# A change to a kernel

A Trainium2 kernel in raw Bass. Each change is traced through the code before it is run; then its result is given, and at the end why.

## The inputs

From the reference program:

~~~python
kernel_name = 'mk_xattn_seq_d1_seqx_r2_1ab7d9'
_drawn_inputs = setup_inputs
def setup_inputs(seed: int=0):
    np.random.seed(seed)
    _w = jnp.asarray
    def _rec_inputs():
        import jax
        import jax.numpy as jnp
        _rk = jax.random.key(seed)
        x = -0.000125 + 0.9999 * jax.random.normal(jax.random.fold_in(_rk, 1), (4, 1024, 1024), jnp.float32)
        _lenS = 1024 - jax.random.randint(jax.random.fold_in(_rk, 7), (4,), 0, max(1, 1024 // 4) + 1, jnp.int32)
        _lenS2 = 2048 - jax.random.randint(jax.random.fold_in(_rk, 8), (4,), 0, max(1, 2048 // 4) + 1, jnp.int32)
        _ctx_1024P = jax.random.normal(jax.random.fold_in(_rk, 11), (4, 16, 512), jnp.float32)
        _ctx_1024c = jax.random.dirichlet(jax.random.fold_in(_rk, 511), 0.3 * jnp.ones((16,), jnp.float32), (4, 2048))
        _ctx_1024t = jnp.einsum('bsk,bkd->bsd', _ctx_1024c, _ctx_1024P)
        _ctx_1024t = _ctx_1024t * jax.lax.rsqrt(jnp.mean(jnp.square(_ctx_1024t)) + 1e-12) * 0.953939
        ctx_1024 = 4.13588e-05 + 0.999923 * (_ctx_1024t + 0.3 * jax.random.normal(jax.random.fold_in(_rk, 611), (4, 2048, 512), jnp.float32))
        return (x, ctx_1024)
    x, ctx_1024 = _rec_inputs()
    def _L0_xattn_setup():
        import jax, jax.numpy as jnp
        import numpy as np
        EPS = 1e-06
        def _rmsnorm(x, w):
            var = jnp.mean(jnp.square(x), axis=-1, keepdims=True)
            return x * jax.lax.rsqrt(var + EPS) * w
        key = jax.random.key(seed)
        ks = jax.random.split(key, 6)
        B, N, M = (4, 2048, 1024)
        d_model, memory_dim = (1024, 512)
        hidden_states = jax.random.normal(ks[0], (B, N, d_model), dtype=jnp.float32)
        memory = jax.random.normal(ks[1], (B, M, memory_dim), dtype=jnp.float32)
        W_mem = jax.random.normal(ks[2], (d_model, memory_dim), dtype=jnp.float32) / np.sqrt(memory_dim)
        W_gate = jax.random.normal(ks[3], (d_model, 2 * d_model), dtype=jnp.float32) / np.sqrt(2 * d_model)
        b_gate = jax.random.normal(ks[4], (d_model,), dtype=jnp.float32) * 0.01
        norm_w = jnp.ones((d_model,), dtype=jnp.float32)
        return {'hidden_states': hidden_states, 'memory': memory, 'W_mem': W_mem, 'W_gate': W_gate, 'b_gate': b_gate, 'norm_w': norm_w}
    _L0_xattn_all = _L0_xattn_setup()
    _L0_xattn_in = {k: v for k, v in _L0_xattn_all.items() if k in ('W_mem', 'W_gate', 'b_gate', 'norm_w')}
    del _L0_xattn_all
    return {'x': x, 'ctx_1024': ctx_1024, 'L0_xattn_W_mem': _L0_xattn_in['W_mem'], 'L0_xattn_W_gate': _L0_xattn_in['W_gate'], 'L0_xattn_b_gate': _L0_xattn_in['b_gate'], 'L0_xattn_norm_w': _L0_xattn_in['norm_w']}
def setup_inputs(seed=0):
    import zlib
    import numpy as np
    out = dict(_drawn_inputs(seed))
    spreads = {'L0_xattn_norm_w': (1.0, 0.2)}
    factors = {'L0_xattn_b_gate': 50.71}
    for name, (base, spread) in spreads.items():
        noise = np.random.default_rng([zlib.crc32(name.encode()), seed]).standard_normal(out[name].shape)
        drawn = base * np.exp(spread * noise) if base else spread * noise
        out[name] = jnp.asarray(drawn.astype(out[name].dtype))
    for name, factor in factors.items():
        out[name] = (out[name] * factor).astype(out[name].dtype)
    return out
~~~

## The kernel

This version passes the check below. Parts that the changes do not touch are left out, as marked.

~~~python
from contextlib import ExitStack
import concourse.bass as bass
from concourse import mybir
ALU = mybir.AluOpType
ACT = mybir.ActivationFunctionType
AX_X = mybir.AxisListType.X
F32 = mybir.dt.float32
F32R = mybir.dt.float32r
P = 128
NQ = 4
SQ = 32
BANK = 512
HI, LO = 0, 1
PASSES = ((HI, HI), (HI, LO), (LO, HI))
RMS_EPS = 1e-6
def build(nc, x, mem, w_mem, w_gate, b_gate, norm_w, out):
    NB, N, D = x.shape
    _, M, C = mem.shape
    ROWS = NB * N
    NBLK = ROWS // BANK
    NUNIT = ROWS // P
    NPAIR = NUNIT // 2
    UPB = N // P
    DT = D // P
# ... lines 25 to 29 left out
    CHX = D // NQ
    CHC = C // NQ
    SCALE = float(D) ** -0.5
# ... lines 33 to 41 left out
    with ExitStack() as ctx:
        def sb(name, shape, dt):
            return ctx.enter_context(nc.sbuf_tensor(name, shape, dt))
        def sem(name):
            return ctx.enter_context(nc.semaphore(name))
        KW = 256
        R1 = sb("region_t", [P, 64 * KW], F32R)
        R2 = sb("region_n", [P, 64 * KW], F32R)
        R3 = sb("region_l", [P, 20 * KW], F32R)
        F = sb("region_f", [P, 48 * KW], F32)
# ... lines 52 to 58 stand in the diff
        sum_part = sb("sum_part", [P, 4], F32)
        sq_mean = sb("sq_mean", [P, 2], F32)
        norm_eps = sb("norm_eps", [P, 1], F32)
        mean_sq = sb("mean_sq", [P, 2], F32)
        rstd = sb("rstd", [P, 2], F32)
        m_half = sb("minus_half", [P, 1], F32)
        f_tile = [F[:, 4 * KW * s:4 * KW * (s + 1)] for s in range(12)]
        f_half = [F[:, 2 * KW * s:2 * KW * (s + 1)] for s in range(24)]
        a_xt = R1[:, 32 * KW:64 * KW].rearrange("p (h t n) -> p h t n", h=2, t=DT)
        a_w = R2[:, 0:32 * KW].rearrange("p (h t c) -> p h t c", h=2, t=DT)
        a_in = F[:, 0:16 * KW]
# ... lines 70 to 87 left out
        NPROD = 7
# ... lines 89 to 101 left out
        GPB, LPB, PPB, HM = UPB, 6, UPB // 2, M // 2
        def region_of(k):
            return (R1, R2)[k % 2]
        def b_mn(b):
            return region_of(b)[:, :].rearrange("p (j h s c) -> p j h s c", j=MB, h=2, s=TPB)
        PT_AT = ((2, 4), (6, 8), (10, 12), (14, 0))
        def b_pt(part, g):
            lo = PT_AT[g][part] * KW
            return R3[:, lo:lo + 2 * KW]
        MN_RAW = (16, 24, 8, 0)
        b_in = [F[:, KW * lo:KW * (lo + 8)] for lo in MN_RAW]
# ... lines 113 to 118 stand in the diff
        def group_of(region, lo, blocks):
            return region[:, lo * KW:(lo + 2 * blocks) * KW].rearrange("p (h f) -> p h f", h=2)
        at_12 = [group_of(R3, 16, 2), group_of(R3, 2, 2)]
# ... lines 122 to 131 left out
        def atf_group(p, n):
            lo, hi = ((0, 2), (4, 8), (3, 4))[n - 1]
# ... lines 134 to 143 left out
        def raw_of(H, j):
            lo = {0: (32, 0), 1: (8, 16)}.get(H, (24 if H % 2 else 16, 32))[j]
# ... lines 146 to 158 left out
        def gemm_of(b, h, pair):
            return [gemm(b, h, k) for k in range(PPB) if pair_of(b, h, k) == pair][0]
# ... lines 161 to 180 left out
        def q_area(L):
# ... lines 182 to 186 left out
            lo = (0, 40, 24, 40, 40, 24)[l] if b == 0 else (40, 24)[l % 2]
            return F[:, KW * lo:KW * (lo + 4)], F[:, KW * (lo + 4):KW * (lo + 8)]
        def q_group(L, n):
            raw, sums = q_area(L)
            return raw[:, 0:2 * CB] if n == 1 else sums if n == 2 else raw[:, 3 * CB:4 * CB]
        def am_unit(b, i):
            return UPB * b + 2 * (PPB - 1 - i // 2) + i % 2
# ... lines 194 to 203 left out
        bank_pair = [ctx.enter_context(nc.psum_tensor(f"banks{i}", [P, 2 * BANK], F32)) for i in range(4)]
# ... lines 205 to 207 left out
        am_bank = [bank[0:2], bank[4:6]]
# ... lines 209 to 227 left out
        mt_t, mt_sum, mt_hi, mt_ready = sem("mt_t"), sem("mt_sum"), sem("mt_hi"), sem("mt_ready")
        mn_loaded = [sem(f"mn_loaded{j}") for j in range(MB)]
        mn_hi, mn_ready = sem("mn_hi"), sem("mn_ready")
        uq_loaded = [sem(f"uq_loaded{r}") for r in range(2)]
        uq_sum, uq_hi, uq_ready = sem("uq_sum"), sem("uq_hi"), sem("uq_ready")
# ... lines 233 to 244 stand in the diff
        ain_loaded, zx_loaded = sem("ain_loaded"), [sem(f"zx_loaded{r}") for r in range(2)]
        ca_t, ca_sum, ca_hi, ca_ready = sem("ca_t"), sem("ca_sum"), sem("ca_hi"), sem("ca_ready")
        gz_prod, gz_seed, gz_ev, gate_done = sem("gz_prod"), sem("gz_seed"), sem("gz_ev"), sem("gate_done")
# ... lines 248 to 258 left out
        def load_quadrants(eng, dst, src, width, signal, part=(0, 1)):
            chunk = width // NQ
            lo, hi = chunk // part[1] * part[0], chunk // part[1] * (part[0] + 1)
# ... lines 262 to 266 left out
        def transpose_blocks(dst, src, tiles, part=(0, 1)):
# ... lines 268 to 274 left out
        def g_raw(k, t):
            if k == 0:
                return a_in.rearrange("p (b t j) -> p b t j", t=DT, j=SQ)[:, :, t]
            return a_in1[t // HT][:, :, t % HT]
        def w_piece(t, n):
            src = a_wf.rearrange("p t (q c j) -> p t c q j", q=NQ, j=SQ)
            return (src[:, t, 2 * n:2 * n + 2],
                    *(a_w[:, part, t, 2 * P * n:2 * P * (n + 1)].rearrange("p (c q j) -> p c q j", q=NQ, j=SQ)
                      for part in (HI, LO)))
        def w_count(t, c):
# ... lines 285 to 291 stand in the diff
        EV_S1, EV_C11, EV_S2, EV_S4, EV_C22, EV_S3, EV_C21, EV_C12 = range(1, 9)
        NEV = 8
        W7 = {A11: 1, A12: 2, A22: 7, S4: 3, S3: 4, S2: 5, S1: 6}
# ... lines 295 to 302 left out
        def _(sp):
            for h, (lo, hi) in enumerate(LEAD):
                load_quadrants(sp, a_in, w_gate[0:BANK, D:2 * D], D, g0_loaded[h],
                               part=(lo // (hi - lo), DT // (hi - lo)))
                for q in range(NQ):
                    sp.dma_start(a_wf[SQ * q:SQ * (q + 1), lo:hi],
                                 w_mem[CHX * q + SQ * lo:CHX * q + SQ * hi, :].rearrange(
                                     "(t j) c -> j t c", j=SQ)).then_inc(w_loaded[h], 16)
                if h > 0:
                    first = 2 * ((h - 1) % 2)
                    for q in range(NQ):
                        col = D + CHX * q + SQ * 2 * (h - 1)
                        sp.dma_start(a_in1[(h - 1) // 2][SQ * q:SQ * (q + 1), :, first:first + 2],
                                     w_gate[BANK:2 * BANK, col:col + 2 * SQ].rearrange(
                                         "(b i) (t j) -> i b t j", i=SQ, j=SQ)).then_inc(g1_loaded[h - 1], 16)
            def load_half(name):
# ... lines 319 to 328 left out
                for q in range(NQ):
                    lo = CHX * q + CHX // 2 * h
# ... lines 331 to 384 left out
            def store_zx(pair, u, cols, count, signal):
                sp.wait_ge(z_ev, pair * NEV + count)
# ... lines 387 to 402 left out
            def load_raw(H, j):
                if H < HG:
                    m = HM * (H % 2) + BANK * j
                    rows = mem[H // 2, m:m + BANK, :]
                else:
                    rows = w_mem[BANK * j:BANK * (j + 1), :]
                load_quadrants(sp, raw_of(H, j), rows, C, mt_loaded[j])
            def load_mn(b, g):
                v = b_in[g].rearrange("p (s c) -> p s c", s=TPB)
                for q in range(NQ):
                    r = HM * (g // 2) + HM // NQ * q + P * (g % 2)
                    sp.dma_start(v[SQ * q:SQ * (q + 1)],
                                 mem[b, r:r + P, :].rearrange("(s i) c -> i s c", i=SQ)).then_inc(mn_loaded[g], 16)
            def load_q(L):
                unit = UPB * (L // LPB) + 2 * left_pair(L)
                sp.dma_start(q_area(L)[0].rearrange("p (u f) -> p u f", u=2),
                             q_dram[unit:unit + 2].rearrange("u p f -> p u f")).then_inc(uq_loaded[L % 2], 16)
# ... lines 420 to 429 left out
            store_zx(p, 0, slice(0, BANK), EV_C11, zx_stored[0])
            store_zx(p, 1, slice(0, D), EV_C21, zx_stored[2])
            store_zx(p, 0, slice(BANK, D), EV_C12, zx_stored[1])
            store_zx(p + 1, 0, slice(0, BANK), EV_C11, zx_stored[0])
            sp.wait_ge(z_ev, (NPAIR - 1) * NEV + EV_S4)
            load_q(1)
            store_zx(p + 1, 1, slice(0, D), EV_C21, zx_stored[2])
            store_zx(p + 1, 0, slice(BANK, D), EV_C12, zx_stored[1])
# ... lines 438 to 448 stand in the diff
                sp.dma_start(prob_dram[unit, :, HM * h:HM * (h + 1)], unit_tile(s_out[k % 2], u)
                             ).then_inc(p_stored[k % 2][u], 16)
            def load_px(b, i):
                unit, dst = am_unit(b, i), b_px(i)
                if i == 0:
                    sp.wait_ge(uq_ready, 3 * (LPB * b + 5))
                elif i == 1:
                    sp.wait_ge(uq_ready, 3 * (LPB * b + 6))
                elif i == 3:
                    for u in range(2):
                        sp.wait_ge(p_stored[0][u], 16 * (GPB * (b + 1) // 2))
                else:
                    sp.wait_ge(pt_t, (UPB * b + i - 1) * MB)
                for h in range(2):
                    G = gemm_of(b, h, PPB - 1 - i // 2)
                    sp.wait_ge(p_stored[G % 2][i % 2], 16 * (G // 2 + 1))
                    for q in range(NQ):
                        m = HM * h + HM // NQ * q
                        sp.dma_start(dst[SQ * q:SQ * (q + 1), HM * h:HM * (h + 1)].rearrange("i (b m) -> i b m", b=TPB),
                                     prob_dram[unit, :, m:m + HM // NQ].rearrange("(b i) m -> i b m", i=SQ)
                                     ).then_inc(px_loaded[i % 2][h], 16)
            def store_am(b, i):
# ... lines 471 to 477 stand in the diff
                for dst, kh, ch in ((b12, 0, 1), (b11, 0, 0), (b22, 1, 1), (b21, 1, 0)):
                    sp.dma_start(dst.rearrange("p (t n) -> p t n", t=CH),
# ... lines 480 to 491 left out
            for b in range(NB):
# ... lines 493 to 497 left out
                store_p(b, 0, 0, 0)
                sp.wait_ge(uq_ready, 3 * (L + 2))
                load_q(L + 3)
                store_p(b, 0, 0, 1)
                store_p(b, 0, 1, 0)
                store_p(b, 0, 1, 1)
# ... lines 504 to 533 stand in the diff
                store_p(b, 1, 2, 0)
                load_px(b, 1)
                store_p(b, 1, 2, 1)
                if b < NB - 1:
                    load_raw(H + 2, 0)
                store_p(b, 1, 3, 0)
                load_px(b, 2)
                store_p(b, 1, 3, 1)
                if b < NB - 1:
                    for u in range(2):
                        sp.wait_ge(p_stored[1][u], 16 * (GPB * (b + 1) // 2))
                    load_raw(H + 2, 1)
                else:
                    sp.wait_ge(mn_ready, NB * MB)
                    load_wc()
                for i in range(1, UPB):
# ... lines 550 to 555 left out
                    if i == 3:
                        if b < NB - 1:
                            sp.wait_ge(mt_t, 4 * (H + 3))
                        else:
                            for u in range(2):
                                sp.wait_ge(p_stored[1][u], 16 * (GPB * NB // 2))
                        load_raw(H + 3, 1)
                    if i == UPB - 2:
# ... lines 564 to 566 left out
                        else:
                            sp.wait_ge(am_stored, 64 * (NUNIT - UPB))
# ... lines 569 to 573 left out
            sp.wait_ge(pt_t, NUNIT * MB)
# ... lines 575 to 580 left out
            sp.wait_ge(ca_ready, NGROUP)
            load_zx(1, 1)
            def load_xres(p):
# ... lines 584 to 591 stand in the diff
                if ahead:
                    sp.wait_ge(gc_ev, p * NGEV)
                    load_zx(p + 1, 1 - par)
# ... lines 595 to 608 left out
            for n, h in enumerate((1, 0)):
                sp.wait_ge(out_ready, NUNIT + n)
# ... lines 611 to 616 left out
        def _(pool):
# ... lines 618 to 620 left out
            def w_sums(H, *ids):
                b11, b21, b12, b22, t1, t2, t3, t4 = w_blocks(H)
                for n in ids:
                    if n == 1:
                        if H == HG:
                            pool.wait_ge(wc_loaded, 16 * 4)
                        else:
                            pool.wait_ge(mt_t, 4 * (w_turn(H) + 1))
                        a, b, dst = b12, b11, t1
                    elif n == 2:
                        pool.wait_ge(mt_sum, 4 * H + 1)
                        a, b, dst = b22, t1, t2
                    elif n == 3:
                        a, b, dst = b22, b12, t3
                    else:
                        pool.wait_ge(mt_sum, 4 * H + 3)
                        pool.wait_ge(mt_ready, NPROD * H + 1)
                        a, b, dst = b21, t2, t4
                    nc.gpsimd.tensor_tensor(dst, a, b, ALU.subtract).then_inc(mt_sum, 1)
            def q_sums(L):
                raw, sums = q_area(L)
# ... lines 642 to 646 left out
                nc.gpsimd.tensor_tensor(s1, a21, a22, ALU.add).then_inc(uq_sum, 1)
                nc.gpsimd.tensor_tensor(s3, a11, a21, ALU.subtract).then_inc(uq_sum, 1)
                pool.wait_ge(uq_sum, 4 * L + 1)
                nc.gpsimd.tensor_tensor(s2, s1, a11, ALU.subtract).then_inc(uq_sum, 1)
                pool.wait_ge(uq_sum, 4 * L + 3)
                nc.gpsimd.tensor_tensor(s4, a12, s2, ALU.subtract).then_inc(uq_sum, 1)
# ... lines 653 to 658 left out
            w_sums(0, 1, 2)
# ... lines 660 to 662 left out
            for b in range(NB):
                H, L = 2 * b, LPB * b
                if b == 0:
                    q_sums(1)
# ... lines 667 to 673 stand in the diff
                    q_lo(L, 3)
# ... lines 675 to 683 stand in the diff
                w_sums(H + 2, 1, 2, 3, 4)
                if b < NB - 1:
                    q_sums(L + 6)
                    q_lo(L + 6, 1, 2)
                    q_sums(L + 7)
                else:
                    w_sums(H + 3, 4)
# ... lines 691 to 704 left out
            def last_root(u, first, second):
                a, b = (sum_part[:, 2 * u + h:2 * u + h + 1] for h in (u, 1 - u))
                pool.wait_ge(sq_done, NUNIT - 2 + first)
                nc.gpsimd.tensor_tensor(mean_sq[:, u:u + 1], a, norm_eps[:], ALU.add).then_inc(var_done, 1)
                pool.wait_ge(sq_done, NUNIT - 2 + second)
                pool.wait_ge(var_done, NUNIT - 2 + 2 * u + 1)
                nc.gpsimd.tensor_tensor(mean_sq[:, u:u + 1], mean_sq[:, u:u + 1], b, ALU.add).then_inc(var_done, 1)
                pool.wait_ge(var_done, NUNIT - 2 + 2 * u + 2)
# ... lines 713 to 717 left out
        def _(act):
# ... lines 719 to 722 left out
            def split_tile(k, t):
                act.wait_ge(g_tile_t[k], t + 1)
                nc.scalar.copy((a_xt, a_xt1)[k][:, HI, t, :], g_slot(k, t)).then_inc(g_tile_hi[k], 1)
# ... lines 726 to 738 left out
            def w7_split(i, src):
                nc.scalar.copy(z_w[i][:, HI], quarter(src)).then_inc(w7_hi, 1)
            for h, (lo, hi) in enumerate(LEAD):
                for t in range(lo, hi):
                    split_tile(0, t)
                act.wait_ge(w_loaded[h], 16 * NQ)
# ... lines 745 to 809 left out
            def w_hi_of(H, *ids):
                for n in ids:
# ... lines 812 to 819 left out
                    elif H == 1:
                        act.wait_ge(z_prod, LAST_PAIR + NPROD)
                    elif H % 2 == 0:
                        act.wait_ge(s_prod[n], GPB * (H // 2))
# ... lines 824 to 827 left out
            def q_hi(L, *ids):
                b, l = divmod(L, LPB)
                for n in ids:
                    if n == 1:
                        act.wait_ge(uq_loaded[L % 2], 16 * (L // 2 + 1))
                    elif n == 2:
                        act.wait_ge(uq_sum, 4 * (L + 1))
                    last_use = s_prod[(4, 5, 7)[n - 1]]
                    if b == 0 and l < 2:
                        act.wait_ge(z_prod, LAST_PAIR + ((2, 4, 4), (5, 5, 5))[l][n - 1])
                    elif l == 0:
                        if n < 3:
                            act.wait_ge(last_use, GPB * b)
                        else:
                            act.wait_ge(av_done, UPB * b * MB)
                    elif l == 1:
                        act.wait_ge(av_done, UPB * b * MB - (3, 1, 0)[n - 1])
                    elif l == 2 and n == 2 and b > 0:
                        act.wait_ge(av_done, UPB * b * MB)
                    else:
                        act.wait_ge(last_use, GPB * b + (0, 0, 1, 2, 5, 6)[l])
                    nc.scalar.copy(left_group(L, n)[:, HI], q_group(L, n)).then_inc(uq_hi, 1)
            def mn_hi_of(b, g):
                act.wait_ge(mn_loaded[g], (b + 1) * (16 * NQ))
                for n in (2 * g + 1, 2 * g + 2):
                    if n <= NPROD:
                        act.wait_ge(s_prod[n], gemm(b, 0, PPB - 1) + 1)
                nc.scalar.copy(b_mn(b)[:, g, HI].rearrange("p s c -> p (s c)"), b_in[g]).then_inc(mn_hi, 1)
# ... lines 856 to 863 left out
            def keep_22(b, h, k):
                G = gemm(b, h, k)
                act.wait_ge(s_prod[2], G + 1)
                if G >= 2:
                    act.wait_ge(p_stored[k % 2][1], 16 * (G // 2))
# ... lines 869 to 875 left out
            def keep_12(b, h, k):
                G = gemm(b, h, k)
                act.wait_ge(s_prod[3], G + 1)
                if G >= 2:
# ... lines 880 to 890 stand in the diff
                fill(0)
                keep_12(b, h, k)
                if k:
                    exps(b, h, k - 1, 1)
                elif h:
                    exps(b, 0, PPB - 1, 1)
                fill(1)
                exps(b, h, k, 0)
            def pt_hi_of(b, i, g):
                A = UPB * b + i
                act.wait_ge(pt_t, A * MB + g + 1)
                if i > 0:
                    act.wait_ge(av_done, (A - 1) * MB + g + 1)
                elif g < MB - 1:
                    act.wait_ge(s_prod[5], GPB * (b + 1) - 1)
# ... lines 906 to 925 stand in the diff
                    pt_hi_of(b, 0, 2)
# ... lines 927 to 934 stand in the diff
                if following and i > 0:
                    pt_hi_of(b, i + 1, 0)
                first_half(b, i)
                if following:
                    pt_hi_of(b, i + 1, 1)
                    pt_hi_of(b, i + 1, 2)
                late()
            w_hi_of(0, 1, 2, 3, 4)
            q_hi(0, 1, 2, 3)
            w_hi_of(0, 5, 6, 7)
            def fill_first(b, k):
                H, L = 2 * b, LPB * b
                def fill(n):
                    if b == 0:
# ... lines 949 to 955 stand in the diff
                    if k == 0 and n == 0:
                        q_hi(L, 3)
                    if k < 3:
# ... lines 959 to 965 stand in the diff
                L = LPB * b
                def fill(n):
                    if k in (1, 2):
                        q_hi(L + 3 + k, *((1, 2), (3,))[n])
                        if n == 1:
                            mn_hi_of(b, k + 1)
                    elif k == 0:
# ... lines 973 to 976 left out
            def split_at(par, n, p):
                nc.scalar.copy((at_12, at_s, at_22)[n - 1][par][:, HI], atf_group(p, n)).then_inc(ca_hi, 1)
# ... lines 979 to 1008 left out
            def seed_z(p):
                act.wait_ge(gz_prod, p * NPROD + 1)
# ... lines 1011 to 1015 left out
            def copy_c(p, product, dst, ps):
                act.wait_ge(gc_prod, p * NPROD + product)
# ... lines 1018 to 1078 left out
        def _(dve):
            def split_w(t):
                for n in range(2):
                    dve.wait_ge(w_hi, 2 * t + n + 1)
                    src, hi, lo = w_piece(t, n)
# ... lines 1084 to 1270 left out
            dve.wait_ge(z_ready, NPROD + 2)
# ... lines 1272 to 1275 left out
            dve.wait_ge(z_ready, NPROD + 6)
            z_transpose(2, 1)
            z_split(1, 6)
            def second_sums(i):
                if i == 1:
                    dve.wait_ge(z_ready, 2 * NPROD)
# ... lines 1282 to 1288 left out
            def w_transpose(H, j, halves=(0, 1)):
                t = w_turn(H)
                dve.wait_ge(mt_loaded[j], (t + 1) * (16 * NQ))
                src = raw_of(H, j).rearrange("p (b t j) -> p t b j", t=CT, j=SQ)
                for kh in halves:
                    if H == 0:
                        dve.wait_ge(z_ready, NPROD * (NPAIR - 1) + ((2, NPROD - 1), (NPROD, NPROD))[j][kh])
                    else:
                        dve.wait_ge(mt_ready, NPROD * H)
# ... lines 1298 to 1301 left out
                    if H % 2 == 0 and H > 0:
                        dve.wait_ge(mn_ready, MB * (H // 2))
                    nc.vector.transpose(w_blocks(H)[2 * j + kh].rearrange("p (t b i) -> p t b i", t=CH, i=SQ),
                                        src[:, CH * kh:CH * (kh + 1)]).then_inc(mt_t, 1)
            def w_sums(H, *ids):
                b11, b21, b12, b22, t1, t2, t3, t4 = w_blocks(H)
                for n in ids:
                    if n == 1:
                        dve.wait_ge(mt_t, 4 * (w_turn(H) + 1))
                        a, b, dst = b12, b11, t1
                    elif n == 2:
                        dve.wait_ge(mt_sum, 4 * H + 1)
                        a, b, dst = b22, t1, t2
                    elif n == 3:
                        dve.wait_ge(mt_sum, 4 * H + 2)
                        a, b, dst = b22, b12, t3
                    else:
                        dve.wait_ge(mt_ready, NPROD * H + 1)
                        a, b, dst = b21, t2, t4
                    nc.vector.tensor_tensor(dst, a, b, ALU.subtract).then_inc(mt_sum, 1)
            def w_lo(H, *ids):
                for n in ids:
                    dve.wait_ge(mt_hi, NPROD * H + n)
# ... lines 1325 to 1334 stand in the diff
                nc.vector.reduce_max(half_max[:, col:col + 1], bank_pair[2 * (k % 2) + 1 - u][:], AX_X
                                     ).then_inc(max_done[u], 1)
# ... lines 1337 to 1347 stand in the diff
                dve.wait_ge(copy_12, G + 1)
                s_cf = s_bank[k % 2][3]
                nc.vector.tensor_tensor(s_cf, s_cf, quad(s_out[k % 2], 0, 1), ALU.add).then_inc(add_12, 1)
                dve.wait_ge(add_12, G + 1)
                dve.wait_ge(s_prod[4], G + 1)
                unit_max(b, h, k, 0)
            def add_last(b, h, k):
                G = gemm(b, h, k)
                dve.wait_ge(s_prod[5], G + 1)
                dve.wait_ge(copy_22, G + 1)
                s_ca, s_cx, _, _ = s_bank[k % 2]
                nc.vector.tensor_tensor(s_cx, s_ca, quad(s_out[k % 2], 1, 1), ALU.add).then_inc(add_22, 1)
            def close_1(b, h, k):
                G = gemm(b, h, k)
                dve.wait_ge(s_prod[7], G + 1)
                dve.wait_ge(add_22, G + 1)
# ... lines 1364 to 1374 left out
            def pt_transpose(b, i, g):
                A = UPB * b + i
                if g % 2 == 0:
                    dve.wait_ge(px_loaded[i % 2][g // 2], (A // 2 + 1) * (16 * NQ))
                if i == 0 and g < 2:
                    dve.wait_ge(exp_done[0], GPB * (b + 1) - 1)
                else:
                    dve.wait_ge(pt_ready, A * MB + g - 1)
                v = b_px(i)[:, HM * (g // 2):HM * (g // 2 + 1)].rearrange("p (b k j) -> p k b j", b=TPB, j=SQ)
                nc.vector.transpose(ps_t[g % 2].rearrange("p (k b i) -> p k b i", k=TPB, i=SQ),
                                    v[:, TPB * (g % 2):TPB * (g % 2 + 1)]).then_inc(pt_t, 1)
            def pt_lo_of(b, i, g):
# ... lines 1387 to 1417 stand in the diff
                if i > 0:
                    join_halves(b, i - 1)
                if i % 2 == 0:
# ... lines 1421 to 1451 left out
            def split_at(p, n, par, tile=1):
                dve.wait_ge(ca_hi, p * NGROUP + n)
                group = (at_12, at_s, at_22)[n - 1][par]
                minus_hi(group[:, LO], atf_group(tile, n), group[:, HI]).then_inc(ca_ready, 1)
            c_ain_units = [c_ain[:, C * u:C * (u + 1)] for u in range(2)]
            def gate_part(p, par, product, ps, u, h, opened=0):
                dve.wait_ge(gz_prod, p * NPROD + product)
# ... lines 1459 to 1461 left out
                nc.vector.tensor_tensor(v, ps[:], v, ALU.add).then_inc(gz_ev, 1)
            def context_part(p, par, product, copied, ps, u, h):
                dve.wait_ge(gc_prod, p * NPROD + product)
                dve.wait_ge(gc_copy, p * 3 + copied)
                v = quad(c_u[par], u, h)
                nc.vector.tensor_tensor(v, ps[:], v, ALU.add).then_inc(gc_ev, 1)
            def gated(p, par, u, h, src, product=0, opened=0):
                if product:
                    dve.wait_ge(gc_prod, p * NPROD + product)
# ... lines 1471 to 1475 left out
            def scale(p, par, u):
                dve.wait_ge(rstd_done, p * 2 + (u + 1))
                v = unit_tile(c_u[par], u)
                nc.vector.scalar_tensor_tensor(out=v, in0=v, scalar=rstd[:, u:u + 1], in1=c_nw, op0=ALU.mult,
                                               op1=ALU.mult).then_inc(out_ready, 1)
# ... lines 1481 to 1525 left out
            def residual(u, h, count):
# ... lines 1527 to 1529 left out
                nc.vector.tensor_tensor(v, v, quad(c_xres, u, h), ALU.add).then_inc(fused_done, 1)
# ... lines 1531 to 1550 left out
            def fill_first(b, k):
                H = 2 * b
                def fill(n):
                    if b == 0:
# ... lines 1555 to 1560 stand in the diff
                        if k == 3 and n == 0:
                            w_sums(1, 4)
                            w_lo(1, 2)
                        if k == 3 and n == 1:
                            w_lo(1, 3, 4)
                    elif k > 0 and n < 2:
                        w_lo(H + 1, 2 * k - 1 + n)
                return fill
            def fill_second(b, k):
                H = 2 * b
                def fill(n):
                    if k == 0 and n == 0:
                        w_lo(H + 1, *((5, 6) if b == 0 else (7,)))
# ... lines 1574 to 1589 stand in the diff
                def early():
                    if b < NB - 1 and i == 0:
                        w_transpose(H + 2, 0)
                    if i == 5:
                        w_lo(H + 2, 7)
                    if i == 7:
                        w_transpose(H + 3, 1)
                        w_sums(H + 3, 1, 2, 3)
# ... lines 1598 to 1610 left out
            for b in range(NB):
                for k in range(PPB):
                    scores_dve(b, 0, k, fill_first(b, k))
# ... lines 1614 to 1619 stand in the diff
                    products_dve(b, UPB - 1, fill_early(b, UPB - 1), following=False)
                    join_halves(b, UPB - 1)
            LU = NB - 1, UPB - 1
            pt_lo_of(*LU, 3)
# ... lines 1624 to 1645 left out
            dve.wait_ge(mt_ready, NPROD * (HC + 1))
# ... lines 1647 to 1670 left out
            nc.vector.tensor_tensor_reduce(out=quad(c_gate[0], 1, 0), in0=v, in1=v, scale=1.0 / D, scalar=0.0,
                                           op0=ALU.mult, op1=ALU.add, accum_out=sum_part[:, 2:3]).then_inc(sq_done, 1)
            scale(LP, 1, 0)
            dve.wait_ge(rstd_done, NUNIT)
            for h in (1, 0):
                v = quad(c_u[1], 1, h)
                nc.vector.scalar_tensor_tensor(out=v, in0=v, scalar=rstd[:, 1:2], in1=c_nw[:, BANK * h:BANK * (h + 1)],
                                               op0=ALU.mult, op1=ALU.mult).then_inc(out_ready, 1)
        @block.tensor
        def _(pe):
# ... lines 1681 to 1769 left out
            def score_product(b, h, k, n):
                G, H, L = gemm(b, h, k), 2 * b + h, left_of(b, h, k)
# ... lines 1772 to 1812 left out
            def with_memory(b, i, g):
                A = UPB * b + i
# ... lines 1815 to 1911 left out
~~~

## The check

Each version is built for the chip and then run in the instruction-level simulator with its race detector on. The run must end, and the outputs must be finite and agree with the reference within bounds. A version can fail by a data race, a semaphore race, a deadlock, NaN or inf, wrong values, a read of memory that it has not written, or a refusal by the build. The simulator fills memory that was never written with NaN and refuses most reads of bytes that still belong to an earlier tile.

## Change 1, to the kernel above

~~~diff
--- before.py
+++ after.py
@@ -52,7 +52,6 @@
         prob = sb("prob", [P, M], F32)
         am_out = sb("am_out", [P, C], F32)
         half_max = sb("half_max", [P, 2 * UPB], F32)
-        run_max = sb("run_max", [P, UPB], F32)
         neg_max = sb("neg_max", [P, 2 * UPB], F32)
         half_sum = sb("half_sum", [P, 2 * UPB], F32)
         weight = sb("weight", [P, 4 * UPB], F32)
@@ -113,6 +112,7 @@
         def b_px(i):
             return F[:, 24 * KW:32 * KW] if i == 1 else (F[:, 40 * KW:48 * KW], prob[:])[i % 2]
         s_out = [prob[:], F[:, 32 * KW:40 * KW]]
+        am_buf = [am_out[:], F[:, 32 * KW:34 * KW]]
         CH = CT // 2
         CB = CH * P
         NGROUP = 3
@@ -233,12 +233,12 @@
         s_prod = [None] + [sem(f"s_prod{n}") for n in range(1, 8)]
         copy_b, copy_12, copy_22 = sem("copy_b"), sem("copy_12"), sem("copy_22")
         add_12, add_22 = sem("add_12"), sem("add_22")
-        max_done, run_done = [sem(f"max_done{u}") for u in range(2)], [sem(f"run_done{u}") for u in range(2)]
+        max_done = [sem(f"max_done{u}") for u in range(2)]
         neg_ready, exp_done = [sem(f"neg_ready{u}") for u in range(2)], [sem(f"exp_done{u}") for u in range(2)]
         p_stored = [[sem(f"p_stored{r}{u}") for u in range(2)] for r in range(2)]
         px_loaded = [[sem(f"px_loaded{r}{h}") for h in range(2)] for r in range(2)]
         pt_t, pt_hi, pt_ready = sem("pt_t"), sem("pt_hi"), sem("pt_ready")
-        wt_diff, wt_exp, wt_step = sem("wt_diff"), sem("wt_exp"), sem("wt_step")
+        wt_exp, wt_step = sem("wt_exp"), sem("wt_step")
         av_done, first_part, am_ready, am_stored = sem("av_done"), sem("first_part"), sem("am_ready"), sem("am_stored")
         wc_loaded = sem("wc_loaded")
         nw_loaded, xres_loaded = sem("nw_loaded"), sem("xres_loaded")
@@ -285,7 +285,7 @@
             return 2 * t + c // 2 + 1
         def quarter(v):
             return v.rearrange("p (t n) -> p t n", t=HT)
-        NWT = 4
+        NWT = 5
         def minus_hi(dst, src, hi):
             return nc.vector.tensor_tensor(dst, src, hi.bitcast(F32), ALU.subtract)
         FIRST = (A11, A12, S3, S2, S1, A22, S4)
@@ -438,11 +438,11 @@
             sp.wait_ge(mt_sum, 4)
             sp.wait_ge(mt_ready, 4)
             load_raw(1, 0)
-            sp.wait_ge(mt_ready, 6)
-            load_raw(1, 1)
             for i in range(3):
                 sp.wait_ge(zx_stored[i], 16 * NPAIR)
             load_q(2)
+            sp.wait_ge(mt_ready, 6)
+            load_raw(1, 1)
             def store_p(b, h, k, u):
                 G, unit = gemm(b, h, k), UPB * b + 2 * pair_of(b, h, k) + u
                 sp.wait_ge(exp_done[u], G + 1)
@@ -471,7 +471,7 @@
                 sp.wait_ge(am_ready, UPB * b + i + 1)
                 v = am_dram[am_unit(b, i)].rearrange("(q i) (b c) -> b i q c", q=NQ, b=TPB)
                 for n in range(TPB):
-                    sp.dma_start(v[n], am_out[SQ * n:SQ * (n + 1), :].rearrange("i (q c) -> i q c", q=NQ)
+                    sp.dma_start(v[n], am_buf[i % 2][SQ * n:SQ * (n + 1), :].rearrange("i (q c) -> i q c", q=NQ)
                                  ).then_inc(am_stored, 16)
             def load_wc():
                 b11, b21, b12, b22 = w_blocks(HG)[0:4]
@@ -504,30 +504,25 @@
                 if b == 0:
                     sp.wait_ge(uq_ready, 3 * (L + 3))
                     load_mn(b, 1)
-                else:
-                    sp.wait_ge(mt_ready, NPROD * (H + 1) + 3)
-                    sp.wait_ge(mt_sum, 4 * (H + 2))
-                    load_mn(b, 0)
                 store_p(b, 0, 2, 0)
                 sp.wait_ge(uq_ready, 3 * (L + 4))
                 load_q(L + 4)
+                store_p(b, 0, 2, 1)
+                sp.wait_ge(mt_ready, NPROD * (H + 1) + 3)
+                sp.wait_ge(mt_sum, 4 * (H + 2))
+                load_mn(b, 0)
+                store_p(b, 0, 3, 0)
                 if b > 0:
                     load_mn(b, 1)
-                store_p(b, 0, 2, 1)
-                if b == 0:
-                    sp.wait_ge(mt_ready, NPROD * (H + 1) + 3)
-                    sp.wait_ge(mt_sum, 4 * (H + 2))
-                    load_mn(b, 0)
-                store_p(b, 0, 3, 0)
+                store_p(b, 0, 3, 1)
                 sp.wait_ge(mt_ready, NPROD * (H + 1) + 6)
                 load_mn(b, 2)
-                store_p(b, 0, 3, 1)
-                sp.wait_ge(mt_ready, NPROD * (H + 2))
-                load_mn(b, 3)
                 store_p(b, 1, 0, 0)
                 sp.wait_ge(mn_ready, b * MB + 2)
                 load_q(L + 5)
                 store_p(b, 1, 0, 1)
+                sp.wait_ge(mt_ready, NPROD * (H + 2))
+                load_mn(b, 3)
                 store_p(b, 1, 1, 0)
                 store_p(b, 1, 1, 1)
                 load_px(b, 0)
@@ -584,8 +579,8 @@
                 sp.dma_start(c_xres.rearrange("p (u d) -> p u d", u=2),
                              x_rows[bass.ds(p * (2 * P), 2 * P), :].rearrange("(u p) d -> p u d", u=2)
                              ).then_inc(xres_loaded, 16)
+            sp.wait_ge(am_stored, 64 * NUNIT)
             load_xres(0)
-            sp.wait_ge(am_stored, 64 * NUNIT)
             def pair_out(p, par, ahead=True, am_ahead=True):
                 sp.wait_ge(fused_done, p * 2)
                 load_xres(p)
@@ -667,7 +662,6 @@
                     q_lo(1, 1, 2, 3)
                     q_sums(2)
                     q_lo(2, 1, 2, 3)
-                    w_sums(1, 1)
                     q_sums(3)
                     q_lo(3, 1, 2, 3)
                 else:
@@ -675,9 +669,9 @@
                     q_lo(L + 1, 1, 2, 3)
                     q_sums(L + 2)
                     q_lo(L + 2, 1, 2, 3)
-                    w_sums(H + 1, 4)
                     q_sums(L + 3)
                     q_lo(L + 3, 1, 2, 3)
+                    w_sums(H + 1, 4)
                 for l in (4, 5):
                     q_sums(L + l)
                     q_lo(L + l, 1, 2, 3)
@@ -880,11 +874,16 @@
                     act.wait_ge(p_stored[k % 2][0], 16 * (G // 2))
                 nc.scalar.copy(quad(s_out[k % 2], 0, 1), s_bank[k % 2][0]).then_inc(copy_12, 1)
             def exps(b, h, k, u):
+                if b > 0 and h == 0 and k == 1 and u == 0:
+                    act.wait_ge(am_stored, 64 * UPB * b)
                 act.wait_ge(neg_ready[u], gemm(b, h, k) + 1)
                 unit = 2 * pair_of(b, h, k) + u
                 nc.scalar.activation(unit_tile(s_out[k % 2], u), bank_pair[2 * (k % 2) + 1 - u][:], ACT.Exp,
                                      bias=neg_max[:, UPB * h + unit:UPB * h + unit + 1], scale=SCALE,
                                      accum_out=half_sum[:, UPB * h + unit:UPB * h + unit + 1]).then_inc(exp_done[u], 1)
+                if h:
+                    nc.scalar.activation(weight[:, unit:unit + 1], neg_max[:, unit:unit + 1], ACT.Exp,
+                                         bias=neg_max[:, UPB + unit:UPB + unit + 1], scale=-1.0).then_inc(wt_exp, 1)
             def scores_act(b, h, k, fill):
                 seed_b(b, h, k)
                 keep_22(b, h, k)
@@ -906,20 +905,16 @@
                 else:
                     act.wait_ge(s_prod[7], GPB * (b + 1))
                 nc.scalar.copy(b_pt(HI, g), ps_t[g % 2]).then_inc(pt_hi, 1)
-            def weight_exp(b, i):
-                Q = PPB * b + i // 2
-                act.wait_ge(wt_diff, Q + 1)
-                lo = 2 * (PPB - 1 - i // 2)
-                nc.scalar.activation(weight[:, lo:lo + 2], weight[:, lo:lo + 2], ACT.Exp, scale=SCALE
-                                     ).then_inc(wt_exp, 1)
             def first_half(b, i):
                 A = UPB * b + i
                 act.wait_ge(av_done, A * MB + 2)
                 act.wait_ge(wt_step, NWT * (PPB * b + i // 2 + 1))
-                if A > 0:
-                    act.wait_ge(am_stored, 64 * A)
+                if A > 1:
+                    act.wait_ge(am_stored, 64 * (A - 1))
+                if i == 1:
+                    act.wait_ge(p_stored[1][0], 16 * (GPB * (b + 1) // 2))
                 col = 3 * UPB + am_unit(0, i)
-                nc.scalar.activation(am_out[:], am_bank[i % 2][0], ACT.Copy, scale=weight[:, col:col + 1]
+                nc.scalar.activation(am_buf[i % 2], am_bank[i % 2][0], ACT.Copy, scale=weight[:, col:col + 1]
                                      ).then_inc(first_part, 1)
             def products_act(b, i, early=lambda: None, late=lambda: None, following=True):
                 if i == 0:
@@ -927,8 +922,6 @@
                 pt_hi_of(b, i, 3)
                 if i == 0:
                     pt_hi_of(b, 1, 0)
-                if i % 2 == 0:
-                    weight_exp(b, i)
                 if i == 0:
                     exps(b, 1, PPB - 1, 1)
                 early()
@@ -949,7 +942,7 @@
                         if k == 0:
                             q_hi(L + 1, *((1,), (2, 3))[n])
                         if k in (1, 2):
-                            q_hi(L + k + 1, *((1, 2), (3,))[n])
+                            q_hi(L + k + 1, *((1, 2), (3,))[n] if k == 2 else ((1,), (2, 3))[n])
                         if k > 0:
                             w_hi_of(H + 1, *(((), (1,)), ((), (2,)), ((3, 4), (5, 6, 7)))[k - 1][n])
                         return
@@ -959,7 +952,7 @@
                         q_hi(L + k + 1, *((1, 2), (3,))[n])
                         if n == 1:
                             w_hi_of(H + 1, 2 * k + 1, 2 * k + 2)
-                    elif n == 0:
+                    elif n == 1:
                         w_hi_of(H + 1, 7)
                 return fill
             def fill_second(b, k):
@@ -1325,10 +1318,14 @@
                     w = c_w[w_region(H)][n - 1]
                     minus_hi(w[:, LO].rearrange("p t n -> p (t n)"), w_product(H, n),
                              w[:, HI].rearrange("p t n -> p (t n)")).then_inc(mt_ready, 1)
-            def mn_lo(b, g):
+            def mn_lo(b, g, *parts):
                 dve.wait_ge(mn_hi, b * MB + g + 1)
-                minus_hi(b_mn(b)[:, g, LO].rearrange("p s c -> p (s c)"), b_in[g],
-                         b_mn(b)[:, g, HI].rearrange("p s c -> p (s c)")).then_inc(mn_ready, 1)
+                for part in parts:
+                    ss, cols = slice(2 * part, 2 * part + 2), slice(4 * KW * part, 4 * KW * (part + 1))
+                    op = minus_hi(b_mn(b)[:, g, LO, ss].rearrange("p s c -> p (s c)"), b_in[g][:, cols],
+                                  b_mn(b)[:, g, HI, ss].rearrange("p s c -> p (s c)"))
+                    if part == 1:
+                        op.then_inc(mn_ready, 1)
             def unit_max(b, h, k, u):
                 G, unit = gemm(b, h, k), 2 * pair_of(b, h, k) + u
                 col = UPB * h + unit
@@ -1337,11 +1334,11 @@
                 dve.wait_ge(max_done[u], G + 1)
                 m = half_max[:, col:col + 1]
                 if h:
-                    nc.vector.tensor_tensor(run_max[:, unit:unit + 1], m, half_max[:, unit:unit + 1], ALU.max
-                                            ).then_inc(run_done[u], 1)
-                    dve.wait_ge(run_done[u], PPB * b + k + 1)
-                    m = run_max[:, unit:unit + 1]
-                nc.vector.tensor_scalar(neg_max[:, col:col + 1], m, -SCALE, None, ALU.mult).then_inc(neg_ready[u], 1)
+                    nc.vector.tensor_scalar(neg_max[:, col:col + 1], m, half_max[:, unit:unit + 1], -SCALE, ALU.max,
+                                            ALU.mult).then_inc(neg_ready[u], 1)
+                else:
+                    nc.vector.tensor_scalar(neg_max[:, col:col + 1], m, -SCALE, None, ALU.mult
+                                            ).then_inc(neg_ready[u], 1)
             def close_0(b, h, k):
                 G = gemm(b, h, k)
                 dve.wait_ge(s_prod[6], G + 1)
@@ -1387,31 +1384,35 @@
                 dve.wait_ge(pt_hi, (UPB * b + i) * MB + g + 1)
                 minus_hi(b_pt(LO, g), ps_t[g % 2], b_pt(HI, g)).then_inc(pt_ready, 1)
             def weights_of_halves(b, i):
-                Q, lo = PPB * b + i // 2, 2 * (PPB - 1 - i // 2)
-                w, total, inverse, scaled = (weight[:, UPB * n + lo:UPB * n + lo + 2] for n in range(4))
-                nc.vector.tensor_tensor(w, half_max[:, lo:lo + 2], run_max[:, lo:lo + 2], ALU.subtract
-                                        ).then_inc(wt_diff, 1)
-                dve.wait_ge(wt_exp, Q + 1)
+                Q, pair = PPB * b + i // 2, PPB - 1 - i // 2
+                G = gemm_of(b, 1, pair)
+                dve.wait_ge(wt_exp, 2 * (G - PPB * (b + 1) + 1))
                 for u in range(2):
-                    dve.wait_ge(exp_done[u], gemm_of(b, 1, PPB - 1 - i // 2) + 1)
-                nc.vector.tensor_tensor(total, w, half_sum[:, lo:lo + 2], ALU.mult).then_inc(wt_step, 1)
-                dve.wait_ge(wt_step, NWT * Q + 1)
-                nc.vector.tensor_tensor(total, total, half_sum[:, UPB + lo:UPB + lo + 2], ALU.add).then_inc(wt_step, 1)
+                    dve.wait_ge(exp_done[u], G + 1)
+                col = [[weight[:, UPB * n + 2 * pair + u:UPB * n + 2 * pair + u + 1] for n in range(4)]
+                       for u in range(2)]
+                total, inverse = (weight[:, UPB * n + 2 * pair:UPB * n + 2 * pair + 2] for n in (1, 2))
+                for u in range(2):
+                    unit = 2 * pair + u
+                    nc.vector.tensor_scalar(col[u][1], col[u][0], half_sum[:, unit:unit + 1],
+                                            half_sum[:, UPB + unit:UPB + unit + 1], ALU.mult, ALU.add
+                                            ).then_inc(wt_step, 1)
                 dve.wait_ge(wt_step, NWT * Q + 2)
                 nc.vector.reciprocal(inverse, total).then_inc(wt_step, 1)
                 dve.wait_ge(wt_step, NWT * Q + 3)
-                nc.vector.tensor_tensor(scaled, w, inverse, ALU.mult).then_inc(wt_step, 1)
+                for u in range(2):
+                    nc.vector.tensor_scalar(col[u][3], col[u][0], col[u][2], None, ALU.mult).then_inc(wt_step, 1)
             def join_halves(b, i):
                 A, col = UPB * b + i, 2 * UPB + am_unit(0, i)
                 dve.wait_ge(av_done, A * MB + MB)
                 dve.wait_ge(first_part, A + 1)
-                nc.vector.scalar_tensor_tensor(out=am_out[:], in0=am_bank[i % 2][1], scalar=weight[:, col:col + 1],
-                                               in1=am_out[:], op0=ALU.mult, op1=ALU.add).then_inc(am_ready, 1)
+                nc.vector.scalar_tensor_tensor(out=am_buf[i % 2], in0=am_bank[i % 2][1], scalar=weight[:, col:col + 1],
+                                               in1=am_buf[i % 2], op0=ALU.mult, op1=ALU.add).then_inc(am_ready, 1)
             def products_dve(b, i, early=lambda: None, late=lambda: None, following=True):
                 if i == 0:
                     pt_transpose(b, 0, 3)
                     pt_lo_of(b, 0, 2)
-                    mn_lo(b, 3)
+                    mn_lo(b, 3, 0, 1)
                     pt_transpose(b, 1, 0)
                     close_1(b, 1, PPB - 1)
                 pt_lo_of(b, i, 3)
@@ -1555,6 +1556,7 @@
                         if k == 1 and n < 2:
                             w_transpose(1, n)
                         if k == 2 and n == 0:
+                            w_sums(1, 1)
                             w_lo(1, 1)
                         if k == 2 and n == 1:
                             w_sums(1, 2, 3)
@@ -1574,16 +1576,14 @@
                     if b == 0 and k == 0 and n == 1:
                         w_lo(1, 7)
                     if k == 0 and n == 1:
-                        mn_lo(b, 0)
-                    if k in (1, 2) and n == 1:
-                        mn_lo(b, k)
+                        mn_lo(b, 0, 0, 1)
+                    if k in (1, 2) and n < 2:
+                        mn_lo(b, k, n)
                     if k == 3 and n == 0:
                         pt_transpose(b, 0, 0)
                         pt_transpose(b, 0, 1)
                     if k == 3 and n == 1:
                         pt_lo_of(b, 0, 0)
-                        pt_transpose(b, 0, 2)
-                        pt_lo_of(b, 0, 1)
                 return fill
             def fill_early(b, i):
                 H = 2 * b
@@ -1614,6 +1614,8 @@
                 for k in range(PPB):
                     scores_dve(b, 1, k, fill_second(b, k))
                 add_last(b, 1, PPB - 1)
+                pt_lo_of(b, 0, 1)
+                pt_transpose(b, 0, 2)
                 for i in range(UPB - 1):
                     products_dve(b, i, fill_early(b, i), fill_late(b, i))
                 if b < NB - 1:
~~~

### Trace

1. The diff, in order.
 - `run_max` is dropped. `am_buf = [am_out[:], F[:, 32 * KW:34 * KW]]` is new.
 - Semaphores `run_done` and `wt_diff` are dropped, and NWT goes from 4 to 5.
 - SP: `load_raw(1, 1)` moves behind `load_q(2)`, `store_am` reads `am_buf[i % 2]`, the `load_mn` calls are reordered against `store_p`, and `load_xres(0)` moves behind the wait on `am_stored`.
 - Pool: `w_sums(1, 1)` is removed and `w_sums(H + 1, 4)` comes later.
 - ACT: `exps` gains an `am_stored` wait and, for h=1, a weight Exp on `wt_exp`. `weight_exp` is gone, `first_half` has new waits and a new target, and the fills shift.
 - DVE: `mn_lo` is split in parts, `unit_max` is fused, `weights_of_halves` is rewritten with five increments, `join_halves` uses `am_buf`, `w_sums(1, 1)` is added, and `pt_lo_of(b,0,1)` and `pt_transpose(b,0,2)` move behind `add_last`.

2. Maximum and weight arithmetic. For h=1, `tensor_scalar(neg_max[col], m, half_max[unit], -SCALE, max, mult)` gives -SCALE*max(m1, m0), as before. The weight is exp(-neg_max[unit] + neg_max[UPB+unit]) = exp(SCALE*m0 - SCALE*max). The old form was exp(SCALE*(m0-max)). They are equal. The [P,1] scalars are fp32 in SBUF, which the Trainium skill allows on VectorE. `max_done[u]` is waited for before `m` is read, and the older `half_max` column was covered by a wait on the same semaphore in an earlier gemm. Closed.

3. `wt_exp` count. UPB=1024/128=8, PPB=4, GPB=8. For b=0, pair of k=3: G=7, so the wait is 2*(7-4+1)=8, and four h=1 gemms with two units each give 8. For b=1, k=0: G=12, wait 2*(12-8+1)=10, which is 8 from batch 0 plus 2. The count matches. All increments come from ACT in one order.

4. `wt_step`. Q=0: two `tensor_scalar` give 2, the wait is 2, the reciprocal gives 3, the wait is 3, and two products give 5. `first_half` waits for 5*(Q+1). The two totals write different columns. Closed.

5. `mn_lo` parts. Part 0 on n=0 and part 1 on n=1 both follow `mn_hi >= b*MB+g+1`. Only part 1 increments `mn_ready`. Does that increment cover part 0? The DVE queue is strict FIFO, and the Trainium skill says that the next DVE op does not start until the pipe empties unless it is not held, so this is not a full completion claim. Both parts are dense ops of the same size in order; it is left as a minor point.

6. `w_sums(1, 1)` on DVE: n=1 waits for `mt_t >= 4*(w_turn(1)+1)`, whose transposes stand in k=1 of the same DVE stream. `w_sums(1, 2, 3)` follows with `mt_sum` 5 and 6. No cycle shows.

7. Is F[:, 32*KW:34*KW] free against the score output? `s_out[1]` is F 32..40 KW, and the u=0 tile starts at 32. `if i == 1: act.wait_ge(p_stored[1][0], 16 * (GPB * (b + 1) // 2))` is 64 at b=0, which is four odd-k gemms. All u=0 tiles have been read out. In the next batch, `keep_12` writes quad(0,1), which is 34..36 KW. Quad (0,0) is first written by `exps(b,0,1,0)`, which waits for `am_stored >= 64*UPB*b`. The score side closes.

8. Who else uses F 32..40 KW? `raw_of(H, j)` gives `lo = {0: (32, 0), 1: (8, 16)}.get(H, (24 if H % 2 else 16, 32))[j]`. For every H>=2 and j=1, lo=32. `load_raw` moves BANK=512 rows of C=512 fp32 over 128 partitions, so 2048 columns, which is 8 KW: F 32..40 KW. The lines behind `lo` are left out, yet `load_raw(H + 2, 1)` waits for `p_stored[1][u]` for both u first, the condition for `s_out[1]`, which is this same range. So the landing zone of `load_raw(H+2,1)` and `load_raw(H+3,1)` contains all of `am_buf[1]`.

9. Batch 0, load of H=2, j=1. SP issues it before `for i in range(1, UPB)`. ACT's `first_half(0,1)` waits for `av_done >= 6`, `wt_step >= 5` and `p_stored[1][0] >= 64`. A=1, so there is no `am_stored` wait. No term directly names `mt_loaded[1]` or `mt_t`. Could the DVE stream order it indirectly, through `w_transpose(2, 1)` standing in the late fill? Those lines are left out, so this instance stays open.

10. Batch 0, load of H=3, j=1. At SP i=3: `sp.wait_ge(mt_t, 4 * (H + 3))`, which is 12, then `load_raw(H + 3, 1)` into F 32..40 KW. The value 12 is reached when turns 0, 1 and 2 have four transposes each. The transpose that reads this load is printed: `if i == 7: w_transpose(H + 3, 1)` in `fill_early`. Therefore the raw tile must live in F 32..40 KW from SP's i=3 until DVE's i=7.

11. Accesses of `am_buf[1]` in that window include:
 - `first_half(0,3)`, ACT write.
 - `join_halves(0,3)`, DVE read and write inside `products_dve(0,4)`.
 - `store_am(0,3)`, DMA read.
 - `first_half(0,5)`, ACT write.
 - `join_halves(0,5)`, DVE write inside `products_dve(0,6)`, ahead of the transpose in `products_dve(0,7)`.

12. Does anything order the unit-5 write against the load? `first_half(0,5)` waits for `am_stored >= 64*4`, thus units 0..3 stored, for `av_done >= 22` and for `wt_step`. Whether `store_am(0,3)` is issued behind the load on SP stands in lines left out. The load signals `mt_loaded[1]`, which DVE waits for only in `w_transpose(H+3,1)` at i=7. So the ACT and DVE writes of unit 5 to 32..34 KW have no wait on this load's `mt_loaded[1]` count among the printed lines.

13. Could the load be ordered safely after unit 5 instead? It would have to be issued after unit 5's join and store. At i=3 the printed wait for b < NB-1 is `mt_t` alone, and a wait for unit 5 there would stand before SP could issue the middle stores. Could it be ordered safely before and still be intact? No: the unit-5 write would then overwrite raw memory rows that the i=7 transpose still needs. Either order is wrong; the unordered one is a race.

14. Unit 3 makes the same conflict: `first_half(0,3)` and `store_am(0,3)` against the load at i=3, with no wait on `am_stored` printed at that load. In the old version `am_out` was a tile of its own, so F 32..40 KW was free for raw rows.

15. Other places. `load_xres(0)` behind all `am_stored` is only later. `exps(b,1,...)` writing `weight` in the next batch comes after the four h=0 gemms. `pt_transpose(b,0,2)` into `ps_t[0]` comes after `pt_lo_of(b,0,0)` in the k=3 fill, and `pt_lo_of(b,0,1)` waits for `pt_hi` 2. No earlier failure shows in them.

16. Weighing. The fault is `am_buf[1]` laid over the raw landing area of the H>=2, j=1 loads. Batch 0 already has it, at units 3 and 5. With a race detector on, the unordered DMA write against ACT's write is met before any output is compared; without it, overwritten memory rows would give wrong values. A data race is forecast.

Verdict before the run: it fails with a data race (chance of passing: 4 in 100).

### Result

The version failed with a data race.

~~~text
RaceCondition: Single-core race (core 0)
WRITE(region_f) without proper synchronization with prior op WRITE(region_f) that updates mt_loaded1 to 144, but this WRITE only waited on mt_loaded1 >= 128. The prior op is SDMA packets on HWDGE queue of SP (qSPDynamicHW) engines 0,1,2,3,4,5,6,7,8,9,10,11,12,13,14,15 (#408 on engine 0).
Prior Instruction I-507 :  SP DMACopy wait:S[p_stored11]>=64 out=[dt.float32@region_f_set+8192:[[12288, 32], [128, 16], [1, 128]]] in=[dt.float32@in_ctx_1024_set+1310720:[[512, 32], [16384, 16], [1, 128]]] queue=qSPDynamicHW mode=Copy oob_is_err=True cce_op=AluOpType.bypass single_packet=False ant_dge_precooked=True  update:S[mt_loaded1]+=16
Current Instruction I-2348 : ACT Activation wait:S[p_stored10]>=64 out=[dt.float32@region_f_set+8192:[[12288, 128], [1, 512]]] in=[dt.float32@banks2_set:[[1024, 128], [1, 512]], 0, dt.float32@weight_set+31:[[32, 128], [1, 1]], 0] func=ActivationFunctionType.Copy  update:S[first_part]++1
~~~

## Why change 1 failed

Another version passed the same check. Against the failing version (the hunks that bear on the fault; 4 others are left out):

~~~diff
--- before.py
+++ after.py
@@ -112,7 +111,6 @@
         def b_px(i):
             return F[:, 24 * KW:32 * KW] if i == 1 else (F[:, 40 * KW:48 * KW], prob[:])[i % 2]
         s_out = [prob[:], F[:, 32 * KW:40 * KW]]
-        am_buf = [am_out[:], F[:, 32 * KW:34 * KW]]
         CH = CT // 2
         CB = CH * P
         NGROUP = 3
@@ -471,7 +469,7 @@
                 sp.wait_ge(am_ready, UPB * b + i + 1)
                 v = am_dram[am_unit(b, i)].rearrange("(q i) (b c) -> b i q c", q=NQ, b=TPB)
                 for n in range(TPB):
-                    sp.dma_start(v[n], am_buf[i % 2][SQ * n:SQ * (n + 1), :].rearrange("i (q c) -> i q c", q=NQ)
+                    sp.dma_start(v[n], am_out[SQ * n:SQ * (n + 1), :].rearrange("i (q c) -> i q c", q=NQ)
                                  ).then_inc(am_stored, 16)
             def load_wc():
                 b11, b21, b12, b22 = w_blocks(HG)[0:4]
@@ -874,8 +872,6 @@
                     act.wait_ge(p_stored[k % 2][0], 16 * (G // 2))
                 nc.scalar.copy(quad(s_out[k % 2], 0, 1), s_bank[k % 2][0]).then_inc(copy_12, 1)
             def exps(b, h, k, u):
-                if b > 0 and h == 0 and k == 1 and u == 0:
-                    act.wait_ge(am_stored, 64 * UPB * b)
                 act.wait_ge(neg_ready[u], gemm(b, h, k) + 1)
                 unit = 2 * pair_of(b, h, k) + u
                 nc.scalar.activation(unit_tile(s_out[k % 2], u), bank_pair[2 * (k % 2) + 1 - u][:], ACT.Exp,
@@ -909,12 +905,10 @@
                 A = UPB * b + i
                 act.wait_ge(av_done, A * MB + 2)
                 act.wait_ge(wt_step, NWT * (PPB * b + i // 2 + 1))
-                if A > 1:
-                    act.wait_ge(am_stored, 64 * (A - 1))
-                if i == 1:
-                    act.wait_ge(p_stored[1][0], 16 * (GPB * (b + 1) // 2))
-                col = 3 * UPB + am_unit(0, i)
-                nc.scalar.activation(am_buf[i % 2], am_bank[i % 2][0], ACT.Copy, scale=weight[:, col:col + 1]
+                if A > 0:
+                    act.wait_ge(am_stored, 64 * A)
+                col = am_unit(0, i)
+                nc.scalar.activation(am_out[:], am_bank[i % 2][0], ACT.Copy, scale=weight[:, col:col + 1]
                                      ).then_inc(first_part, 1)
             def products_act(b, i, early=lambda: None, late=lambda: None, following=True):
                 if i == 0:
@@ -1389,25 +1382,26 @@
                 dve.wait_ge(wt_exp, 2 * (G - PPB * (b + 1) + 1))
                 for u in range(2):
                     dve.wait_ge(exp_done[u], G + 1)
-                col = [[weight[:, UPB * n + 2 * pair + u:UPB * n + 2 * pair + u + 1] for n in range(4)]
-                       for u in range(2)]
-                total, inverse = (weight[:, UPB * n + 2 * pair:UPB * n + 2 * pair + 2] for n in (1, 2))
+                sums = [half_sum[:, UPB * h + 2 * pair:UPB * h + 2 * pair + 2] for h in range(2)]
                 for u in range(2):
                     unit = 2 * pair + u
-                    nc.vector.tensor_scalar(col[u][1], col[u][0], half_sum[:, unit:unit + 1],
-                                            half_sum[:, UPB + unit:UPB + unit + 1], ALU.mult, ALU.add
-                                            ).then_inc(wt_step, 1)
+                    nc.vector.tensor_scalar(half_sum[:, unit:unit + 1], weight[:, unit:unit + 1],
+                                            half_sum[:, unit:unit + 1], half_sum[:, UPB + unit:UPB + unit + 1],
+                                            ALU.mult, ALU.add).then_inc(wt_step, 1)
                 dve.wait_ge(wt_step, NWT * Q + 2)
-                nc.vector.reciprocal(inverse, total).then_inc(wt_step, 1)
+                nc.vector.reciprocal(sums[1], sums[0]).then_inc(wt_step, 1)
                 dve.wait_ge(wt_step, NWT * Q + 3)
                 for u in range(2):
-                    nc.vector.tensor_scalar(col[u][3], col[u][0], col[u][2], None, ALU.mult).then_inc(wt_step, 1)
+                    unit = 2 * pair + u
+                    nc.vector.tensor_scalar(weight[:, unit:unit + 1], weight[:, unit:unit + 1],
+                                            half_sum[:, UPB + unit:UPB + unit + 1], None, ALU.mult
+                                            ).then_inc(wt_step, 1)
             def join_halves(b, i):
-                A, col = UPB * b + i, 2 * UPB + am_unit(0, i)
+                A, col = UPB * b + i, UPB + am_unit(0, i)
                 dve.wait_ge(av_done, A * MB + MB)
                 dve.wait_ge(first_part, A + 1)
-                nc.vector.scalar_tensor_tensor(out=am_buf[i % 2], in0=am_bank[i % 2][1], scalar=weight[:, col:col + 1],
-                                               in1=am_buf[i % 2], op0=ALU.mult, op1=ALU.add).then_inc(am_ready, 1)
+                nc.vector.scalar_tensor_tensor(out=am_out[:], in0=am_bank[i % 2][1], scalar=half_sum[:, col:col + 1],
+                                               in1=am_out[:], op0=ALU.mult, op1=ALU.add).then_inc(am_ready, 1)
             def products_dve(b, i, early=lambda: None, late=lambda: None, following=True):
                 if i == 0:
                     pt_transpose(b, 0, 3)
~~~

The message reports two writes of `F[:, 32 * KW:34 * KW]`, the new `am_buf[1]`.

The prior write is the first quadrant DMA of `load_raw(H + 2, 1)` in batch 0. `raw_of` gives lo 32 for j=1, so it lands in F from column 32*256 = 8192. The loads for H=0 and H=1 bring `mt_loaded[1]` to 128, and this DMA takes it to 144. It waits only for `p_stored[1][u]` at 64.

The later write is `first_half(0, 1)`. Its scale is weight column 31 = 24 + 7, so i=1, and the added wait is `p_stored[1][0]` at 64. That wait proves that the stores have finished with the u=0 tile of `s_out[1]`. It says nothing of the raw rows that SP sends there once the stores are done. ACT had only observed 128.

The repair drops `am_buf`: `first_half`, `join_halves` and `store_am` use `am_out` again, and the wait returns to `am_stored` at 64*A. The two tenants no longer share bytes, which is a cure. In the kernel before the change the same loads were safe because `am_out` was a tensor of its own.

The rule comes from the code and the message, with the DMA skill page: only the full semaphore count proves that data has landed. On a chip either raw memory rows or the attention part can be overwritten, so harm is possible there; not run.

The trace in hindsight. Step 8 decided it: `lo=32` for j=1 lays the raw landing area over `am_buf[1]`. The reported pair is the instance that step 9 left open, i=1 against the load for H=2; the result settles that ACT has no ordering there. Steps 10 to 14 followed the next load, for H=3, and units 3 and 5 instead. It is the same cause by a later instance, which the message does not name. Step 9 rested on the unseen late fill, steps 10 to 14 on SP lines left out around i=3, and step 5 left the uncounted `mn_lo` part as a minor doubt; the message does not concern it, and the printed hunks of the passing version do not touch that split. The passing version has no `am_buf` overlap at units 3 and 5 either.

To carry over. When an output buffer is moved into a region that other phases reuse, list every later tenant of those columns, prefetching loads included, and check that each new write finishes before that tenant's load is issued and its store is ordered before that load's writes, or that both start after that tenant's last reader. A wait on the previous owner's semaphore does not show this, and a wait on the load's completion alone would still let the write destroy rows that are yet to be read.
